# A change to a kernel

A Trainium2 kernel in raw Bass. Each change is traced through the code before it is run; then its result is given, and at the end why.

## The inputs

From the reference program:

~~~python
kernel_name = 'mk_metaformer_d2_conv_nhwc512_r4_8b817d'
~~~

The reference program's inputs, by name, type and shape:

~~~text
x: float32 [16, 16, 16, 128]
L0_conv_kernel: float32 [3, 3, 16, 128]
L0_conv_bias: float32 [128]
L0_ffn_W_router: float32 [128, 32]
L0_ffn_b_router: float32 [32]
L0_ffn_W_up: float32 [8, 128, 341]
L0_ffn_b_up: float32 [8, 341]
L0_ffn_W_down: float32 [32, 341, 128]
L0_ffn_b_down: float32 [32, 128]
L1_conv_qkv_w: float32 [384, 128]
L1_conv_qkv_b: float32 [384]
L1_conv_bias_table: float32 [225, 16]
L1_ffn_gate_w: float32 [8, 128]
L1_ffn_w1: float32 [8, 384, 128]
L1_ffn_w3: float32 [8, 384, 128]
L1_ffn_w2: float32 [8, 128, 384]
~~~

## The kernel

This version passes the check below. Parts that the changes do not touch are left out, as marked.

~~~python
from contextlib import ExitStack, contextmanager
import concourse.bass as bass
from concourse import mybir
F32 = mybir.dt.float32
F16 = mybir.dt.float16
I32 = mybir.dt.int32
BF16 = mybir.dt.bfloat16
ALU = mybir.AluOpType
ACT = mybir.ActivationFunctionType
AX = mybir.AxisListType
P = 128
IMAGES, SIDE = 16, 16
TOKENS = IMAGES * SIDE * SIDE
TILES = TOKENS // P
BLOCKS = TILES // 4
PAD = SIDE + 2
TAPS = 9
EXPERTS_B, GROUPS_B = 32, 8
CAP = TOKENS // EXPERTS_B
FF_B = 341
CHUNKS_B = [(0, 128), (128, 128), (256, FF_B - 256)]
DOWN_B = [P, P, FF_B - 2 * P + 1]
ROW_B = P + EXPERTS_B
HEADS, HDIM, WIN = 16, 8, 64
SCALE = HDIM ** -0.5
CHUNKS_C = 4
EXPERTS_D, FF_D = 8, 384
CHUNKS_D = FF_D // P
PAIRS = 2 * TOKENS
WORD_D = 8
EARLY_D = 6
TILES_D = PAIRS // P + EXPERTS_D
RUN_D = TILES_D - 1
ROWS_D = 6
OUT_D = 6
X_AHEAD = 4
ID_SHIFT = 2048
RANK_DIGITS, DIGIT_BITS = 3, 10
STRIDES = [4 ** k for k in reversed(range(DIGIT_BITS // 2))]
SEG = TOKENS // 4
def constants():
# ... lines 42 to 65 left out
    parts["slot_hi"] = np.broadcast_to(np.tile(np.repeat(np.arange(8), 16), 2), (P, 8 * EXPERTS_B))
    parts["slot_lo"] = np.broadcast_to(np.repeat(np.arange(16), EXPERTS_B), (P, 16 * EXPERTS_B))
    def candidates(stride):
        return np.array([0, stride, 2 * stride, 0.5 - 3 * stride])
# ... lines 70 to 80 left out
def window_mask():
    import numpy as np
    region = np.zeros((SIDE, SIDE))
    cuts = (slice(0, -8), slice(-8, -4), slice(-4, None))
    for a, hs in enumerate(cuts):
        for b, ws in enumerate(cuts):
            region[hs, ws] = 3 * a + b
    win = region.reshape(2, 8, 2, 8).transpose(0, 2, 1, 3).reshape(2, 2, WIN)
    return (-100.0 * (win[:, :, :, None] != win[:, :, None, :])).astype(np.float32).reshape(2, P, WIN)
class Tally:
    def __init__(self):
        self.base, self.steps, self.i, self.per = 0, 0, None, 0
    def next(self):
        self.steps += 1
        return self.now()
    def now(self):
        if self.i is None:
            return self.base + self.steps
        return self.i * self.per + (self.base + self.steps)
    @contextmanager
    def loop(self, eng, rounds, per):
        self.base, self.steps = self.base + self.steps, 0
        with eng.Fori(0, rounds) as i:
            self.i, self.per = i, per
            yield i
            assert self.steps == per, (self.steps, per)
        self.base, self.steps, self.i = self.base + rounds * per, 0, None
def short_pipeline(n, parts):
    for k in range(n + max(lag for _, lag in parts)):
        for fn, lag in parts:
            if 0 <= k - lag < n:
                fn(k - lag)
def metaformer(nc, const_at, x, conv_w, conv_b, w_router, router_bias, w_up, up_bias, w_down,
               qkv_w, qk_bias, v_bias, rel_bias, mask, gate_w, w1, w3, w2, const, out):
    with ExitStack() as ctx:
        def sb(name, shape, dt=F32):
            return ctx.enter_context(nc.sbuf_tensor(name, shape, dt))
        def sem(name):
            return ctx.enter_context(nc.semaphore(name))
        def dram(name, shape, dt=F32):
            return nc.dram_tensor(name, shape, dt, kind="Internal").ap()
        psum = ctx.enter_context(nc.psum_tensor("psum", [P, 8, 512], F32))
# ... lines 123 to 132 left out
        def C(name):
            a, b = const_at[name]
            return cst[:, a:b]
# ... lines 136 to 160 left out
        xn = sb("xn", [P, 2, 4, P])
        xt = sb("xt", [P, 2, 512])
        conv_sb = sb("conv_sb", [P, TAPS, P])
        conv_bs = sb("conv_bs", [P, 1])
# ... lines 165 to 180 left out
        gw = sb("gw", [P, EXPERTS_D])
        w13_sb = sb("w13_sb", [P, EXPERTS_D, 2, FF_D])
        w2_sb = sb("w2_sb", [P, EXPERTS_D, CHUNKS_D, P])
        TE = [P, TILES, EXPERTS_D]
        lg = sb("lg", TE)
# ... lines 186 to 196 left out
        weight1, weight2 = weights[:, 0, :], weights[:, 1, :]
        weights_i = sb("weights_i", [P, 2, TILES])
        n_tile = sb("n_tile", [P, EXPERTS_D, TILES])
        n_run = sb("n_run", [P, EXPERTS_D, TILES])
# ... lines 201 to 212 left out
        PT = [P, 2 * TILES]
# ... lines 214 to 229 left out
        yx_d, at = shared(arena, at, [P, OUT_D, 2, P])
        w2_t, at = shared(arena, at, [P, 4, CHUNKS_D, P])
        w13_t, _ = shared(arena_b, 0, [P, 3, 2, FF_D])
        back1 = extra
        back2 = scratch[:, 0:TILES * P].rearrange("p (t c) -> p t c", c=P)
# ... lines 235 to 285 left out
        dve_seq = sem("dve_seq")
        dve_n = Tally()
        s_zero = sem("s_zero")
        s_pad = sem("s_pad")
        a_sqrt, b_sqrt, c_sqrt, d_sqrt = (sem(f"{s}_sqrt") for s in "abcd")
        a_var, b_var, c_var, d_var = (sem(f"{s}_var") for s in "abcd")
        a_xn = sem("a_xn")
        a_tr = sem("a_tr")
        a_pad = sem("a_pad")
        a_conv = sem("a_conv")
        a_relu = sem("a_relu")
        a_back = sem("a_back")
        a_res = sem("a_res")
        b_xn, b_tr, b_xt, b_logit = (sem(f"b_{s}") for s in ("xn", "tr", "xt", "logit"))
        b_tab = sem("b_tab")
        b_sub, b_exp, b_gate, b_gtab, b_gtr = (sem(f"b_{s}") for s in ("sub", "exp", "gate", "gtab", "gtr"))
        b_cnt, b_sum, b_tot, b_off, b_pos, b_ptr = (sem(f"b_{s}") for s in ("cnt", "sum", "tot", "off", "pos", "ptr"))
        b_oh, b_ohmm, b_ids, b_idt, b_idx, b_int, b_key, b_digit, b_cand, b_sign, b_won, b_higher, b_nsum = (
            sem(f"b_{s}") for s in ("oh", "ohmm", "ids", "idt", "idx", "int", "key", "digit", "cand", "sign", "won",
                                    "higher", "nsum"))
        b_xg, b_xgt, b_up, b_act, b_down, b_y = (
            sem(f"b_{s}") for s in ("xg", "xgt", "up", "act", "down", "y"))
        b_w = [sem(f"b_w{i}") for i in range(2)]
        b_gath = [sem(f"b_gath{i}") for i in range(4)]
        b_sc = [sem(f"b_sc{i}") for i in range(2)]
        b_init = sem("b_init")
        b_one = sem("b_one")
        b_ohhi, b_ohid = sem("b_ohhi"), sem("b_ohid")
        done = sem("done")
        c_ld = [sem(f"c_ld{i}") for i in range(4)]
        (c_sum, c_rel, c_one, c_xn, c_tr, c_xt, c_qkv, c_q, c_k, c_v, c_s, c_sb, c_mx, c_sub, c_exp, c_pt,
         c_pe, c_av, c_o, c_res, c_va, c_vb, c_qb, c_rs) = (sem(f"c_{s}") for s in (
             "sum", "rel", "one", "xn", "tr", "xt", "qkv", "q", "k", "v", "s", "sb", "mx", "sub", "exp",
             "pt", "pe", "av", "o", "res", "va", "vb", "qb", "rs"))
        (d_xn, d_tr, d_xt, d_log, d_dm, d_ex, d_sel, d_pre, d_map, d_oh, d_ohp, d_oht, d_inv, d_idx) = (
            sem(f"d_{s}") for s in ("xn", "tr", "xt", "log", "dm", "ex", "sel", "pre", "map", "oh", "ohp", "oht",
                                    "inv", "idx"))
        d_tab = sem("d_tab")
        d_lane = sem("d_lane")
        d_wt, d_wi, d_ximg, d_xback = (sem(f"d_{n}") for n in ("wt", "wi", "ximg", "xback"))
        c_st = sem("c_st")
        f_scaled = sem("f_scaled")
        e_tr, e_xt, e_h1, e_h3, e_silu, e_act, e_yp, e_y, e_w, e_w2 = (
            sem(f"e_{s}") for s in ("tr", "xt", "h1", "h3", "silu", "act", "yp", "y", "w", "w2"))
        e_ld = [sem(f"e_ld{i}") for i in range(ROWS_D)]
        e_st = [sem(f"e_st{i}") for i in range(OUT_D)]
        f_back = [sem(f"f_back{i}") for i in range(BLOCKS)]
        f_sum = sem("f_sum")
        x_v = x.rearrange("(t p) c -> p t c", p=P)
        out_v = out.rearrange("(t p) c -> p t c", p=P)
        block = ctx.enter_context(nc.Block())
        CONV_LOADS = [(conv_sb[:], conv_w.rearrange("p (t c) -> p t c", t=TAPS)), (conv_bs[:], conv_b)]
        LOADS = [(cst[:, P:], const[:, P:]), (wr_sb[:], w_router), (br_sb[:], router_bias.partition_broadcast(P)),
                 (bu_sb[:], up_bias),
                 (wqkv[:], qkv_w), (qkb[:], qk_bias), (vb_sb[:], v_bias.partition_broadcast(P)), (rel[:, 0, :], rel_bias),
                 (rel[:, 1, :], rel_bias), (msk[:], mask.rearrange("h p j -> p h j")), (gw[:], gate_w),
                 (w13_sb[:, :, 0, :], w1), (w13_sb[:, :, 1, :], w3), (w2_sb[:], w2)]
        def reload(queue, src, dst):
            src_v = src.rearrange("(t p) c -> p t c", p=P)
            for c in range(4):
                queue.dma_start(dst[:, 8 * c:8 * c + 8], src_v[:, 8 * c:8 * c + 8]).then_inc(c_ld[c], 16)
        def tile_experts(engine):
            words = nc.values_load_multi_w_load_instructions(packed_i[0:1, :], engines=(engine,),
                                                             min_val=0, max_val=8 ** WORD_D - 1)[1]
            return lambda t: (words[t // WORD_D] >> (3 * (t % WORD_D))) & 7
        @block.sync
        def _(sp):
            for c in range(4):
                sp.dma_start(x_tok[:, 8 * c:8 * c + 8, :], x_v[:, 8 * c:8 * c + 8, :]).then_inc(ld_x[c], 16)
            for dst, src in LOADS:
                sp.dma_start(dst, src).then_inc(ld_w, 16)
            sp.wait_ge(s_zero, 1)
            for c in range(4):
                sp.dma_start(y_odd.rearrange("(p line) c -> p (line c)", p=P)[:, 1024 * c:1024 * (c + 1)],
                             zeros[:]).then_inc(b_init, 16)
            tab_v = table.rearrange("(t p) c -> p t c", p=P)
            for n in range(BLOCKS):
                sp.wait_ge(b_xn, n + 1)
                sp.dma_start(tab_v[:, 4 * n:4 * n + 4, 0:P], xn[:, 1]).then_inc(b_tab, 16)
            sp.wait_ge(a_res, BLOCKS)
            y_windows = y_even.rearrange("(t win line col) k -> line win col t k", win=2, line=8, col=8)
            for r in range(8):
                for w in range(2):
                    at = 16 * r + 8 * w
                    sp.dma_start(y_windows[r, w], x_tok[at:at + 8]).then_inc(b_init, 16)
            sp.wait_ge(b_gate, 1)
# ... lines 372 to 396 left out
            for b in range(OUT_D):
                sp.wait_ge(e_st[b], 16 * len(range(b, RUN_D, OUT_D)))
            for n in range(BLOCKS):
                for k, dst in enumerate((back1, back2)):
# ... lines 401 to 407 left out
        def _(pool):
# ... lines 409 to 415 left out
            def fetch(e):
                nc.gpsimd.indirect_dma_start(
                    out=rows_b[:, e // 4 % 4, e % 4, :], out_offset=None, in_=table[:, :],
                    in_offset=bass.IndirectOffsetOnAxis(ap=idx[:, e:e + 1], axis=0),
                    bounds_check=last_row, oob_is_err=True,
                ).then_inc(b_gath[e // 4 % 4], 16)
            def add_rows(e):
                pool.wait_ge(b_y, e // 4 + 1)
                if e > 1:
                    pool.wait_ge(b_sc[e % 2], 16 * (e // 2))
                nc.gpsimd.indirect_dma_start(
                    out=(y_even, y_odd)[e % 2][:, :],
                    out_offset=bass.IndirectOffsetOnAxis(ap=idx_w[:, e:e + 1], axis=0),
                    in_=y_b[:, e // 4 % 2, e % 4, :], in_offset=None, bounds_check=last_row,
                    oob_is_err=True, compute_op=ALU.add,
                ).then_inc(b_sc[e % 2], 16)
            LAG = 3
# ... lines 433 to 445 left out
            def value_bias(t):
                pool.wait_ge(c_xn, t + 1)
                xs = x_tok[:, t:t + 1, :]
                nc.gpsimd.tensor_tensor(xs, xs, vb_sb[:].unsqueeze(1), ALU.add).then_inc(c_vb, 1)
            def values(t):
                pool.wait_ge(c_va, t + 1)
                if t > 1:
                    pool.wait_ge(c_av, t - 1)
                nc.gpsimd.tensor_tensor(
                    v_x[:, t % 2, :, :, :, 0:HDIM].rearrange("p w a h d -> p (w a) h d"),
                    extra[:, t:t + 1, :].rearrange("p o (a d) -> p (o a) d", d=HDIM).unsqueeze(2)
                    .to_broadcast([P, 16, 2, HDIM]),
                    C("half").unsqueeze(1).unsqueeze(3).to_broadcast([P, 16, 2, HDIM]), ALU.mult).then_inc(c_v, 1)
            def minus_peak(t):
                pool.wait_ge(c_mx, t + 1)
                v = score[:, t % 2, :].rearrange("p (h j) -> p h j", j=WIN)
                nc.gpsimd.tensor_tensor(v, v, peak[:, t % 2, :].unsqueeze(2).to_broadcast([P, HEADS, WIN]),
                                        ALU.subtract).then_inc(c_sub, 1)
            def residual(t):
                pool.wait_ge(c_o, t + 1)
                pool.wait_ge(c_vb, t + 1)
                xs = x_tok[:, t:t + 1, :]
                nc.gpsimd.tensor_tensor(xs, xs, att[:, t % 2:t % 2 + 1, :], ALU.add).then_inc(c_res, 1)
# ... lines 469 to 479 left out
            def gather(t):
                if ROWS_D <= t < ROWS_D + X_AHEAD:
                    pool.wait_ge(e_tr, t - ROWS_D + 1)
                if t >= ROWS_D + X_AHEAD:
                    pool.wait_ge(e_yp, t - ROWS_D - X_AHEAD + 1)
                nc.gpsimd.indirect_dma_start(
                    out=rows_d[:, t % ROWS_D, :], out_offset=None, in_=normed[:, :],
                    in_offset=bass.IndirectOffsetOnAxis(ap=gather_i[:, t:t + 1], axis=0),
                    bounds_check=last_token, oob_is_err=True).then_inc(e_ld[t % ROWS_D], 16)
            def scatter(t):
                pool.wait_ge(e_y, t + 1)
                nc.gpsimd.indirect_dma_start(
                    out=results[:, :],
                    out_offset=bass.IndirectOffsetOnAxis(ap=dest_i[:, t:t + 1], axis=0),
                    in_=yx_d[:, t % OUT_D, 0, :], in_offset=None, bounds_check=last_result,
                    oob_is_err=True).then_inc(e_st[t % OUT_D], 16)
            AHEAD = 6
            for t in range(AHEAD):
                gather(t)
            pool.wait_ge(d_idx, 2)
            for t in range(RUN_D):
                if t + AHEAD < RUN_D:
                    gather(t + AHEAD)
                if t > 0:
                    scatter(t - 1)
            scatter(RUN_D - 1)
        @block.vector
        def _(dve):
            def stats_of(tiles):
                for t in range(tiles.start, tiles.stop):
                    ins = nc.vector.bn_stats(stats[:, t, :], x_tok[:, t, :])
                ins.then_inc(dve_seq, 1)
                dve.wait_ge(dve_seq, dve_n.next())
# ... lines 513 to 526 left out
            def inverse_root(tiles, sqrt_done, n):
                dve.wait_ge(sqrt_done, n)
                nc.vector.reciprocal(rstd[:, tiles], std[:, tiles]).then_inc(dve_seq, 1)
                dve.wait_ge(dve_seq, dve_n.next())
            def norm(dst, t):
                return nc.vector.tensor_scalar(dst, x_tok[:, bass.ds(t, 1), :], mean[:, bass.ds(t, 1)],
                                               rstd[:, bass.ds(t, 1)], ALU.subtract, ALU.mult)
            def block_variance(n, var_ready, eps):
                tiles = slice(4 * n, 4 * n + 4)
                stats_of(tiles)
                variance(tiles, var_ready, eps)
            def block_norm(n, slot, sqrt_done, ready):
                inverse_root(slice(4 * n, 4 * n + 4), sqrt_done, n + 1)
                for k in range(4):
                    ins = norm(xn[:, slot, k, :], 4 * n + k)
                ins.then_inc(ready, 1)
            def variance_a(n):
                if n % 2 == 0:
                    dve.wait_ge(ld_x[n // 2], 16)
                block_variance(n, a_var, 1e-6)
            def norm_a(n):
                if n > 0:
                    dve.wait_ge(a_tr, n)
                block_norm(n, 0, a_sqrt, a_xn)
            def residual(n):
                dve.wait_ge(a_back, n + 1)
                dve.wait_ge(a_xn, n + 1)
                xs = x_tok[:, 4 * n:4 * n + 4, :]
                nc.vector.tensor_tensor(xs, psum[:, 4 + n % 2, :].rearrange("p (t c) -> p t c", c=P), xs,
                                        ALU.add).then_inc(a_res, 1)
            def variance_b(n):
                dve.wait_ge(a_res, n + 1)
                block_variance(n, b_var, 1e-5)
            def norm_b(n):
                if n > 0:
                    dve.wait_ge(b_tr, n)
                    dve.wait_ge(b_tab, 16 * n)
                block_norm(n, 1, b_sqrt, b_xn)
# ... lines 565 to 592 left out
            def banks(row):
                return row.rearrange("p (a n) -> p a n", a=2)
# ... lines 595 to 601 left out
            def rank_rounds(d):
# ... lines 603 to 618 left out
                dve.wait_ge(b_cand, len(STRIDES) * (d + 1) + d + 1)
                nc.vector.tensor_scalar(thr_digit[:, bass.ds(d, 1)], cand[:, 0:1], -1.0, None,
                                        ALU.add).then_inc(dve_seq, 1)
                dve_n.next()
# ... lines 623 to 625 left out
            with dve_n.loop(dve, RANK_DIGITS - 1, len(STRIDES) + 3) as d:
# ... lines 627 to 630 left out
                dve.wait_ge(b_digit, RANK_DIGITS)
                nc.vector.scalar_tensor_tensor(key[:], key[:], cand[:, 0:1], digit16[:, bass.ds(d + 1, 1)],
                                               ALU.is_equal, ALU.mult).then_inc(dve_seq, 1)
                dve_n.next()
# ... lines 635 to 681 left out
            with dve.Fori(0, TILES // 4) as i:
                for k in range(4):
                    u, b = 4 * i + k, k
                    dve.wait_ge(b_ohmm, u + 1)
                    nc.vector.tensor_tensor(oh_hi[:, b], hi16[:, bass.ds(u, 1), :].rearrange("p o (h e) -> p (o h) e", h=2)
                                            .unsqueeze(2).to_broadcast([P, 2, 8, 16]),
                                            slot_hi[:], ALU.is_equal).then_inc(b_ohhi, 1)
                    nc.vector.tensor_tensor(oh_lo[:, b], lo16[:, bass.ds(u, 1), :].to_broadcast([P, 16, EXPERTS_B]),
                                            slot_lo[:], ALU.is_equal).then_inc(b_oh, 1)
            dve.wait_ge(b_ohmm, 4 + TILES)
# ... lines 692 to 713 left out
            def group_rows(g):
                dve.wait_ge(b_xg, g + 1)
                if g > 1:
                    dve.wait_ge(b_up, 3 * g - 3)
                nc.vector.tensor_copy(xt[:, g % 2, :], psum[:, g % 2, :]).then_inc(b_xgt, 1)
            group_rows(0)
            for g in range(GROUPS_B):
# ... lines 721 to 731 left out
            def heads(ap):
                return ap.rearrange("p (h j) -> p h j", j=WIN)
# ... lines 734 to 740 left out
            def chunk(c):
                return slice(8 * c, 8 * c + 8)
            def chunk_variance(c):
                dve.wait_ge(c_sum, c + 1)
                stats_of(chunk(c))
                variance(chunk(c), c_var, 1e-6)
            def chunk_scale(c):
                inverse_root(chunk(c), c_sqrt, c + 1)
                nc.vector.scalar_tensor_tensor(recentre[:, chunk(c)], mean[:, chunk(c)], -1.0, rstd[:, chunk(c)],
                                               ALU.mult, ALU.mult).then_inc(c_rs, 1)
            def later_chunks(t):
                if 2 < t <= CHUNKS_C + 1:
                    chunk_scale(t - 2)
                if 0 < t < CHUNKS_C:
                    chunk_variance(t)
# ... lines 756 to 760 left out
            def keys(t):
                b = t % 2
                dve.wait_ge(c_q, t + 1)
                dve.wait_ge(c_va, t + 1)
                if t > 1:
                    dve.wait_ge(c_s, t - 1)
                nc.vector.scalar_tensor_tensor(
                    k_x[:, b], psum[:, 1, P:2 * P].unsqueeze(1).to_broadcast([P, 4, P]), qkb[:, 1:2],
                    C("head_of_4").unsqueeze(2).to_broadcast([P, 4, P]),
                    ALU.add, ALU.mult).then_inc(c_k, 1)
            def add_bias(t):
                b = t % 2
                dve.wait_ge(c_s, t + 1)
                if t > 1:
                    dve.wait_ge(c_exp, t - 1)
                nc.vector.tensor_tensor(score[:, b, :].rearrange("p (q n) -> p q n", q=4),
                                        psum[:, 2:6, 0:4 * WIN],
                                        rel[:, b, :].rearrange("p (q n) -> p q n", q=4), ALU.add).then_inc(c_sb, 1)
            def find_peak(t):
                b = t % 2
                dve.wait_ge(c_sb, t + 1)
                nc.vector.tensor_reduce(peak[:, b, :], heads(score[:, b, :]), AX.X, ALU.max).then_inc(c_mx, 1)
            def normalize(t):
                b = t % 2
                dve.wait_ge(c_av, t + 1)
                if t > 1:
                    dve.wait_ge(c_res, t - 1)
                o = psum[:, 0, P:P + HEADS * (HDIM + 1)].rearrange("p (h d) -> p h d", d=HDIM + 1)
                nc.vector.reciprocal(inv_sum[:, b, :], o[:, :, HDIM]).then_inc(c_one, 1)
                dve.wait_ge(c_one, 2 + t + 1)
                nc.vector.tensor_tensor(att[:, b, :].rearrange("p (h d) -> p h d", d=HDIM), o[:, :, 0:HDIM],
                                        inv_sum[:, b, :].unsqueeze(2).to_broadcast([P, HEADS, HDIM]),
                                        ALU.mult).then_inc(c_o, 1)
            def tile_stats(t):
                dve.wait_ge(c_res, t + 1)
                nc.vector.bn_stats(stats[:, t:t + 1, :], x_tok[:, t:t + 1, :]).then_inc(c_st, 1)
            early, late = slice(0, 4 * EARLY_D), slice(4 * EARLY_D, TILES)
            def norm_block(n):
                dve.wait_ge(c_v, 4 * n + 4)
                for k in range(4):
                    ins = norm(extra[:, 4 * n + k:4 * n + k + 1, :], 4 * n + k)
                ins.then_inc(d_xn, 1)
            def early_norm(t):
                if t == early.stop - 1:
                    dve.wait_ge(c_st, early.stop)
                    variance(early, d_var, 1e-5)
                first = early.stop + 1
                if t == first:
                    inverse_root(early, d_sqrt, 1)
                if first <= t < first + EARLY_D:
                    norm_block(t - first)
# ... lines 812 to 818 left out
            def link(ins):
                ins.then_inc(dve_seq, 1)
                dve.wait_ge(dve_seq, dve_n.next())
            def wide(ap):
                return ap.unsqueeze(2).to_broadcast(TE)
# ... lines 824 to 830 left out
            def best(top_of, onehot):
                link(nc.vector.tensor_reduce(top_of[:], lg[:], AX.X, ALU.max))
                link(nc.vector.tensor_tensor(hit[:], lg[:], wide(top_of[:]), ALU.is_equal))
                link(nc.vector.tensor_tensor(hit[:], hit[:], rank8, ALU.mult))
                link(nc.vector.tensor_reduce(rank[:], hit[:], AX.X, ALU.max))
                link(nc.vector.tensor_tensor(onehot[:], rank8, wide(rank[:]), ALU.is_equal))
# ... lines 837 to 860 left out
            for k, onehot in enumerate((first, second)):
                link(nc.vector.tensor_tensor(hit[:], slot_f[:], onehot[:], ALU.mult))
                link(nc.vector.tensor_reduce(slot_of[:, k, :], hit[:], AX.X, ALU.add))
            link(nc.vector.tensor_copy(slot_i[:], slot_of[:]))
            pair_list = "p k t -> p (k t)"
            link(nc.vector.tensor_scalar(part_i[:], slot_i[:], P - 1, None, ALU.bitwise_and))
            link(nc.vector.tensor_copy(slot_lane[:], part_i[:].rearrange(pair_list)))
            link(nc.vector.tensor_scalar(part_i[:], slot_i[:], 7, None, ALU.arith_shift_right))
            link(nc.vector.tensor_copy(slot_tile[:], part_i[:].rearrange(pair_list)))
            for k in range(2):
                pairs = slice(TILES * k, TILES * (k + 1))
                n_p = [P, TILES, TILES_D]
                nc.vector.tensor_tensor(oh_tile[:, pairs, :], tile_no_b[:].unsqueeze(1).to_broadcast(n_p),
                                        slot_tile[:, pairs].unsqueeze(2).to_broadcast(n_p),
                                        ALU.is_equal).then_inc(d_oh, 1)
                nc.vector.tensor_tensor(oh_lane[:, pairs, :], lane_b[:].unsqueeze(1).to_broadcast([P, TILES, P]),
                                        slot_lane[:, pairs].unsqueeze(2).to_broadcast([P, TILES, P]),
                                        ALU.is_equal).then_inc(d_lane, 1)
            link(nc.vector.tensor_tensor(past[:], C("tile_no").unsqueeze(2).to_broadcast([P, TILES_D, EXPERTS_D]),
                                         end_tile[:].unsqueeze(1).to_broadcast([P, TILES_D, EXPERTS_D]), ALU.is_ge))
            link(nc.vector.tensor_reduce(tile_e[:], past[:], AX.X, ALU.add))
            link(nc.vector.tensor_scalar(tile_e[:], tile_e[:], float(EXPERTS_D - 1), None, ALU.min))
            link(nc.vector.tensor_tensor(digits[:], tile_e[:].rearrange("p (n d) -> p n d", d=WORD_D),
                                         C("digit").unsqueeze(1).to_broadcast([P, TILES_D // WORD_D, WORD_D]),
                                         ALU.mult))
            link(nc.vector.tensor_reduce(packed[:], digits[:], AX.X, ALU.add))
            nc.vector.tensor_copy(packed_i[:], packed[:]).then_inc(d_map, 1)
            dve.wait_ge(d_inv, 1)
            link(nc.vector.tensor_copy(pair_f[:], psum[:, 4, 0:TILES_D]))
            link(nc.vector.scalar_tensor_tensor(pair_f[:], psum[:, 4, TILES_D:2 * TILES_D], float(P), pair_f[:],
                                                ALU.mult, ALU.add))
            link(nc.vector.tensor_scalar(gather_i[:], pair_f[:], float(TOKENS - P), None, ALU.add))
            nc.vector.tensor_scalar(gather_i[:], gather_i[:], TOKENS - 1, None, ALU.bitwise_and).then_inc(d_idx, 1)
            link(nc.vector.scalar_tensor_tensor(dest_f[:], pair_f[:], 0.0, C("spare_row"), ALU.is_equal, ALU.mult))
            link(nc.vector.tensor_tensor(dest_f[:], dest_f[:], pair_f[:], ALU.add))
            link(nc.vector.tensor_scalar(dest_i[:], dest_f[:], float(-P), None, ALU.add))
            nc.vector.tensor_scalar(dest_row[:], dest_i[:], 7 * 8, 1, ALU.bitwise_and, ALU.logical_shift_left)
            link(nc.vector.tensor_scalar(dest_win[:], dest_i[:], WIN, 3, ALU.bitwise_and, ALU.arith_shift_right))
            link(nc.vector.tensor_scalar(dest_i[:], dest_i[:], (1 << 15) - P + 7, None, ALU.bitwise_and))
            link(nc.vector.tensor_tensor(dest_row[:], dest_row[:], dest_win[:], ALU.bitwise_or))
            nc.vector.tensor_tensor(dest_i[:], dest_i[:], dest_row[:], ALU.bitwise_or).then_inc(d_idx, 1)
            dve.wait_ge(d_wi, 1)
            link(nc.vector.tensor_copy(weights_i[:].rearrange("p k t -> p (k t)"), psum[:, 7, 0:2 * TILES]))
            dve.wait_ge(d_map, 1)
            expert_of = tile_experts(mybir.EngineType.DVE)
            def tile_weights(t):
                nc.vector.tensor_copy(w13_t[:, t % 3], w13_sb[:, bass.ds(expert_of(t), 1), :, :]
                                      .rearrange("p e k h -> p (e k) h")).then_inc(e_w, 1)
            def down_weights(t):
                if t > 3:
                    dve.wait_ge(e_yp, t - 3)
                nc.vector.tensor_copy(w2_t[:, t % 4], w2_sb[:, bass.ds(expert_of(t), 1), :, :]
                                      .rearrange("p e k h -> p (e k) h")).then_inc(e_w2, 1)
            def product(t):
                b = t % 3
                dve.wait_ge(e_silu, t + 1)
                dve.wait_ge(e_h3, t + 1)
                if t > 2:
                    dve.wait_ge(e_yp, t - 2)
                nc.vector.tensor_tensor(act_d[:, b, :], silu_d[:, b, :], psum[:, 4 + b, 0:FF_D],
                                        ALU.mult).then_inc(e_act, 1)
            for t in range(3):
                tile_weights(t)
            for t in range(2):
                down_weights(t)
            for t in range(RUN_D):
                product(t)
                if t + 3 < RUN_D:
                    tile_weights(t + 3)
                if t + 2 < RUN_D:
                    down_weights(t + 2)
            dve.wait_ge(d_xback, 16)
            for n in range(BLOCKS):
                dve.wait_ge(f_back[n], 16 * 2)
                for t in range(4 * n, 4 * n + 4):
                    ins = nc.vector.scalar_tensor_tensor(x_tok[:, t, :], back1[:, t, :], weights_i[:, 0, t:t + 1],
                                                         x_tok[:, t, :], ALU.mult, ALU.add)
                link(ins)
                dve.wait_ge(f_scaled, n + 1)
                tiles = slice(4 * n, 4 * n + 4)
                nc.vector.tensor_tensor(x_tok[:, tiles, :], x_tok[:, tiles, :], back2[:, tiles, :],
                                        ALU.add).then_inc(f_sum, 1)
        @block.scalar
        def _(act):
            act.dma_start(ident, const[:, 0:P]).then_inc(ld_ident, 16)
            for dst, src in CONV_LOADS:
                act.dma_start(dst, src).then_inc(ld_conv, 16)
            def chunk_root(c):
                act.wait_ge(c_var, c + 1)
                nc.scalar.activation(std[:, 8 * c:8 * c + 8], var_eps[:, 8 * c:8 * c + 8],
                                     ACT.Sqrt).then_inc(c_sqrt, 1)
            def later_roots(t):
                if 1 < t <= CHUNKS_C:
                    chunk_root(t - 1)
            def block_root(n, var_ready, sqrt_done):
                act.wait_ge(var_ready, n + 1)
                nc.scalar.activation(std[:, 4 * n:4 * n + 4], var_eps[:, 4 * n:4 * n + 4],
                                     ACT.Sqrt).then_inc(sqrt_done, 1)
            def pad(n):
                if n == 0:
                    act.wait_ge(s_pad, 1)
                act.wait_ge(a_tr, n + 1)
                nc.scalar.copy(xpad[:, 2 * n:2 * n + 2, 1:SIDE + 1, 1:SIDE + 1],
                               psum[:, 0, :].rearrange("p (n a c) -> p n a c", n=2, a=SIDE)).then_inc(a_pad, 1)
            def relu(n):
                if n == 0:
                    act.wait_ge(ld_conv, 16 * len(CONV_LOADS))
                act.wait_ge(a_conv, n + 1)
                if n > 1:
                    act.wait_ge(a_back, n - 1)
                nc.scalar.activation(conv_t[:, n % 2, :], psum[:, 2 + n % 2, :], ACT.Relu,
                                     bias=conv_bs[:, 0:1]).then_inc(a_relu, 1)
            def evac_b(n):
                act.wait_ge(b_tr, n + 1)
                if n > 1:
                    act.wait_ge(b_logit, n - 1)
                nc.scalar.copy(xt[:, n % 2, :], psum[:, 1, :]).then_inc(b_xt, 1)
            short_pipeline(BLOCKS, [(lambda n: block_root(n, a_var, a_sqrt), 0), (pad, 0), (relu, 2),
                                    (lambda n: block_root(n, b_var, b_sqrt), 4), (evac_b, 5)])
# ... lines 980 to 995 left out
            with act.Fori(0, TILES // 4) as i:
                for k in range(4):
# ... lines 998 to 1000 left out
                    nc.scalar.activation(oh_id[:, b].rearrange("p h a e -> p (h a e)"),
                                         oh_hi[:, b].rearrange("p h a e -> p (h a e)"), ACT.Copy,
                                         scale=cst[:, bass.ds(token0 + u, 1)]).then_inc(b_ohid, 1)
            act.wait_ge(b_one, 1)
            for g in range(GROUPS_B):
# ... lines 1006 to 1017 left out
            def norm_tile(t):
                if t % 8 == 0:
                    act.wait_ge(c_rs, t // 8 + 1)
                if t > 1:
                    act.wait_ge(c_tr, t - 1)
                nc.scalar.activation(xn[:, t % 2, 0, :], x_tok[:, t, :], ACT.Identity, bias=recentre[:, t:t + 1],
                                     scale=rstd[:, t:t + 1]).then_inc(c_xn, 1)
            def evac_normed(t):
                act.wait_ge(c_tr, t + 1)
                if t > 1:
                    act.wait_ge(c_qkv, t - 1)
                nc.scalar.copy(xt[:, t % 2, 0:P], psum[:, 0, 0:P]).then_inc(c_xt, 1)
            def evac_query_value(t):
                act.wait_ge(c_qkv, t + 1)
                if t > 1:
                    act.wait_ge(c_s, t - 1)
                nc.scalar.activation(q_t[:, t % 2, :], psum[:, 1, 0:P], ACT.Identity, bias=qb_scaled[:, 0:1],
                                     scale=SCALE).then_inc(c_q, 1)
                nc.scalar.copy(extra[:, t, :], psum[:, 1, 2 * P:3 * P]).then_inc(c_va, 1)
            def exponent(t):
                b = t % 2
                act.wait_ge(c_sub, t + 1)
                if t > 1:
                    act.wait_ge(c_pt, 2 * t - 2)
                nc.scalar.activation(prob[:, b, :], score[:, b, :], ACT.Exp).then_inc(c_exp, 1)
            def evac_prob(t):
                b = t % 2
                if t > 1:
                    act.wait_ge(c_av, t - 1)
                for h in range(2):
                    act.wait_ge(c_pt, 2 * t + h + 1)
                    nc.scalar.copy(prob_t[:, b, 512 * h:512 * h + 512], psum[:, 6 + h, :]).then_inc(c_pe, 1)
            def evac_block(n):
                act.wait_ge(d_tr, n + 1)
                nc.scalar.copy(xt[:, n % 2, :], psum[:, 3 + n % 2, :]).then_inc(d_xt, 1)
            def early_block(t):
                if t == 4 * EARLY_D + 3:
                    act.wait_ge(d_var, 1)
                    nc.scalar.activation(std[:, 0:4 * EARLY_D], var_eps[:, 0:4 * EARLY_D],
                                         ACT.Sqrt).then_inc(d_sqrt, 1)
                if t == TILES - 1:
                    evac_block(0)
            def late_root():
                act.wait_ge(d_var, 2)
                nc.scalar.activation(std[:, 4 * EARLY_D:], var_eps[:, 4 * EARLY_D:], ACT.Sqrt).then_inc(d_sqrt, 1)
            act.sem_inc(d_xt, 2)
            short_pipeline(TILES, [(norm_tile, 0), (evac_query_value, 2), (evac_normed, 1), (later_roots, 0),
                                   (exponent, 5), (evac_prob, 6), (early_block, 6)])
            for n in range(1, BLOCKS):
                if n == EARLY_D - 1:
                    late_root()
                evac_block(n)
            act.wait_ge(d_dm, 1)
            nc.scalar.activation(ratio[:], ratio[:], ACT.Exp).then_inc(d_ex, 1)
            for k in range(2):
                pairs = slice(TILES * k, TILES * (k + 1))
                act.wait_ge(d_oh, k + 1)
                nc.scalar.activation(oh_value[:, pairs, 0, :], oh_tile[:, pairs, :], ACT.Copy,
                                     scale=C("partition")).then_inc(d_ohp, 1)
            def first_rows(t):
                act.wait_ge(e_tr, t + 1)
                nc.scalar.copy(yx_d[:, (t - X_AHEAD) % OUT_D, 1, :], psum[:, 7 * (t % 2), P:2 * P]).then_inc(e_xt, 1)
            def silu(t):
                act.wait_ge(e_h1, t + 1)
                if t > 2:
                    act.wait_ge(e_act, t - 2)
                nc.scalar.activation(silu_d[:, t % 3, :], psum[:, 1 + t % 3, 0:FF_D], ACT.Silu).then_inc(e_silu, 1)
            def evac_y(t):
                act.wait_ge(e_yp, t + 1)
                if t >= OUT_D:
                    act.wait_ge(e_st[t % OUT_D], 16 * (t // OUT_D))
                n = 2 * P if t + X_AHEAD < RUN_D else P
                nc.scalar.copy(yx_d[:, t % OUT_D].rearrange("p k c -> p (k c)")[:, 0:n],
                               psum[:, 7 * (t % 2), 0:n]).then_inc(e_y, 1)
            for t in range(X_AHEAD):
                first_rows(t)
            for t in range(2):
                silu(t)
            for t in range(RUN_D):
                if t + 2 < RUN_D:
                    silu(t + 2)
                evac_y(t)
            for n in range(BLOCKS):
                act.wait_ge(f_back[n], 16 * 2)
                for t in range(4 * n, 4 * n + 4):
                    ins = nc.scalar.activation(back2[:, t, :], back2[:, t, :], ACT.Copy, scale=weights_i[:, 1, t:t + 1])
                ins.then_inc(f_scaled, 1)
        @block.tensor
        def _(pe):
            def transpose(dst, src):
                return nc.tensor.transpose(dst, src, ident)
            def transpose_a(n):
                pe.wait_ge(a_xn, n + 1)
                if n == 0:
                    pe.wait_ge(ld_ident, 16)
                if n > 0:
                    pe.wait_ge(a_pad, n)
                for k in range(4):
                    ins = transpose(psum[:, 0, P * k:P * (k + 1)], xn[:, 0, k, :])
                ins.then_inc(a_tr, 1)
            def convolve(n):
                if n == 0:
                    pe.wait_ge(ld_conv, 16 * len(CONV_LOADS))
                pe.wait_ge(a_pad, n + 1)
                if n > 1:
                    pe.wait_ge(a_relu, n - 1)
                for tap in range(TAPS):
                    dy, dx = tap // 3, tap % 3
                    ins = nc.tensor.matmul(psum[:, 2 + n % 2, :], conv_sb[:, tap, :],
                                           xpad[:, 2 * n:2 * n + 2, dy:dy + SIDE, dx:dx + SIDE],
                                           start=tap == 0, stop=tap == TAPS - 1)
                ins.then_inc(a_conv, 1)
            def transpose_back(n):
                pe.wait_ge(a_relu, n + 1)
                if n > 1:
                    pe.wait_ge(a_res, n - 1)
                for k in range(4):
                    ins = transpose(psum[:, 4 + n % 2, P * k:P * (k + 1)], conv_t[:, n % 2, P * k:P * (k + 1)])
                ins.then_inc(a_back, 1)
            def transpose_b(n):
                pe.wait_ge(b_xn, n + 1)
                if n > 0:
                    pe.wait_ge(b_xt, n)
                for k in range(4):
                    ins = transpose(psum[:, 1, P * k:P * (k + 1)], xn[:, 1, k, :])
                ins.then_inc(b_tr, 1)
            def route(n):
                if n == 0:
                    pe.wait_ge(ld_w, 16 * len(LOADS))
                pe.wait_ge(b_xt, n + 1)
                for k in range(4):
                    t = 4 * n + k
                    ins = nc.tensor.matmul(psum[:, 6 + t // 16, EXPERTS_B * (t % 16):EXPERTS_B * (t % 16 + 1)],
                                           xt[:, n % 2, P * k:P * (k + 1)], wr_sb[:], start=True, stop=True)
                ins.then_inc(b_logit, 1)
            short_pipeline(BLOCKS, [(transpose_a, 0), (transpose_b, 5), (convolve, 1), (transpose_back, 2),
# ... lines 1154 to 1173 left out
            def higher(d):
                pe.wait_ge(b_higher, d + 1)
                nc.tensor.matmul(psum[:, 3, 4:5], same16[:], n_higher[:], start=True, stop=True,
                                 skip_group_check=True).then_inc(b_nsum, 1)
# ... lines 1178 to 1207 left out
            def group_rows(g):
                pe.wait_ge(b_gath[g % 4], 64 * (g // 4) + 64)
                if g > 1:
                    pe.wait_ge(b_xgt, g - 1)
                for k in range(4):
                    ins = transpose(psum[:, g % 2, P * k:P * (k + 1)], rows_b[:, g % 4, k, 0:P])
                ins.then_inc(b_xg, 1)
            def group_up(g):
                pe.wait_ge(b_xgt, g + 1)
                pe.wait_ge(b_w[g % 2], 32 * (g // 2 + 1))
                for c, (f, n) in enumerate(CHUNKS_B):
                    if g > 0:
                        pe.wait_ge(b_act, 3 * g - 2 + c)
                    nc.tensor.matmul(psum[0:n, 2 + c, :], wu_sb[:, g % 2, f:f + n], xt[:, g % 2, :], start=True,
                                     stop=True).then_inc(b_up, 1)
            def group_down(g):
# ... lines 1224 to 1239 left out
            def products(t):
# ... lines 1241 to 1244 left out
                for k in range(2):
                    nc.tensor.matmul(psum[:, 1, P * k:P * (k + 1)], wqkv[:, P * k:P * (k + 1)], xt[:, b, 0:P],
                                     start=True, stop=True)
                for w in range(2):
                    for h in range(2):
                        o = psum[WIN * h:WIN * h + WIN, 1, 2 * P + WIN * w:2 * P + WIN * (w + 1)]
                        cols = slice(2 * P + WIN * h, 2 * P + WIN * (h + 1))
                        ins = nc.tensor.matmul(o, xt[:, b, WIN * w:WIN * (w + 1)], wqkv[:, cols], start=True, stop=True)
                ins.then_inc(c_qkv, 1)
            def transpose_normed(t):
                pe.wait_ge(c_xn, t + 1)
                if t > 0:
                    pe.wait_ge(c_xt, t)
                if t > 6:
                    pe.wait_ge(c_o, t - 6)
                transpose(psum[:, 0, 0:P], xn[:, t % 2, 0, :]).then_inc(c_tr, 1)
# ... lines 1261 to 1273 left out
            def transpose_prob(t):
                pe.wait_ge(c_exp, t + 1)
                for h in range(2):
                    if t > 0:
                        pe.wait_ge(c_pe, 2 * t + h - 1)
                    for k in range(4):
                        at = 512 * h + P * k
                        ins = transpose(psum[:, 6 + h, P * k:P * (k + 1)], prob[:, t % 2, at:at + P])
                    ins.then_inc(c_pt, 1)
# ... lines 1283 to 1297 left out
            def gate_block(n):
                if n == 0:
                    pe.wait_ge(c_sb, TILES)
                if n < BLOCKS:
                    pe.wait_ge(d_xn, n + 1)
                    pe.wait_ge(d_xt, n + 1)
                    for k in range(4):
                        ins = transpose(psum[:, 3 + n % 2, P * k:P * (k + 1)], extra[:, 4 * n + k, :])
                    ins.then_inc(d_tr, 1)
                if n > 0:
                    pe.wait_ge(d_xt, 2 + n)
                    for k in range(4):
                        t = 4 * (n - 1) + k
                        ins = nc.tensor.matmul(psum[:, 2, EXPERTS_D * t:EXPERTS_D * (t + 1)],
                                               xt[:, (n - 1) % 2, P * k:P * (k + 1)], gw[:], start=True, stop=True)
                    ins.then_inc(d_log, 1)
            def early_gate(t):
                if t >= TILES - 3:
                    gate_block(t - (TILES - 3))
            short_pipeline(TILES, [(products, 2), (transpose_normed, 1), (transpose_prob, 6), (scores, 3),
                                   (weigh_values, 7), (early_gate, 7)])
            for n in range(3, BLOCKS + 1):
                gate_block(n)
            pe.wait_ge(d_sel, 1)
            flat = chosen[:].rearrange("p t e -> p (t e)")
            nc.tensor.matmul(psum[:, 3, 0:256], tri_b[:], flat, start=True, stop=True)
            nc.tensor.matmul(psum[:, 3, 256:512], ones_b[:], flat, start=True, stop=True).then_inc(d_pre, 1)
            pe.wait_ge(d_wt, 1)
            nc.tensor.matmul(psum[:, 7, 0:2 * TILES], C("to_window"), weights[:].rearrange("p k t -> p (k t)"),
                             start=True, stop=True).then_inc(d_wi, 1)
            for j in range(2 * TILES):
                if j % TILES == 0:
                    pe.wait_ge(d_lane, j // TILES + 1)
                    pe.wait_ge(d_oht, j // TILES + 1)
                    pe.wait_ge(d_ohp, j // TILES + 1)
                ins = nc.tensor.matmul(psum[:, 4, 0:2 * TILES_D], oh_lane[:, j, :],
                                       oh_value[:, j].rearrange("p a n -> p (a n)"), start=j == 0,
                                       stop=j == 2 * TILES - 1)
            ins.then_inc(d_inv, 1)
            pe.wait_ge(d_map, 1)
            pe.wait_ge(d_idx, 2)
            def rows_t(t):
                pe.wait_ge(e_ld[t % ROWS_D], 16 * (t // ROWS_D + 1))
                if t == 1:
                    pe.wait_ge(e_w, 1)
                if 2 <= t < X_AHEAD + 2:
                    pe.wait_ge(e_xt, t - 1)
                if t >= X_AHEAD + 2:
                    pe.wait_ge(e_y, t - X_AHEAD - 1)
                ins = transpose(psum[:, 7 * (t % 2), P:2 * P], rows_d[:, t % ROWS_D, :])
                if t < X_AHEAD:
                    ins.then_inc(e_tr, 1)
            def up(t):
                b = t % 3
                x_t = yx_d[:, (t - X_AHEAD) % OUT_D, 1, :]
                pe.wait_ge(e_w, t + 1)
                if t < X_AHEAD:
                    pe.wait_ge(e_xt, t + 1)
                else:
                    pe.wait_ge(e_y, t - X_AHEAD + 1)
                if t > 2:
                    pe.wait_ge(e_silu, t - 2)
                for c in range(0, FF_D, P):
                    ins = nc.tensor.matmul(psum[:, 1 + b, c:c + P], w13_t[:, b, 0, c:c + P], x_t,
                                           start=True, stop=True)
                ins.then_inc(e_h1, 1)
                if t > 2:
                    pe.wait_ge(e_act, t - 2)
                for c in range(0, FF_D, P):
                    ins = nc.tensor.matmul(psum[:, 4 + b, c:c + P], w13_t[:, b, 1, c:c + P], x_t,
                                           start=True, stop=True)
                ins.then_inc(e_h3, 1)
            def down(t):
                pe.wait_ge(e_w2, t + 1)
                pe.wait_ge(e_act, t + 1)
                if t > 1:
                    pe.wait_ge(e_y, t - 1)
                for k in range(CHUNKS_D):
                    ins = nc.tensor.matmul(psum[:, 7 * (t % 2), 0:P], act_d[:, t % 3, P * k:P * (k + 1)],
                                           w2_t[:, t % 4, k, :], start=k == 0, stop=k == CHUNKS_D - 1)
                ins.then_inc(e_yp, 1)
            for t in range(X_AHEAD):
                rows_t(t)
            for t in range(2):
                up(t)
            for t in range(RUN_D):
                if t + 2 < RUN_D:
                    up(t + 2)
                if t + X_AHEAD < RUN_D:
                    rows_t(t + X_AHEAD)
                down(t)
_IN_NAMES = ["x", "conv_w", "conv_b", "w_router", "b_router", "w_up", "b_up", "w_down",
             "qkv_w", "qk_bias", "v_bias", "rel_bias", "mask", "gate_w", "w1", "w3", "w2", "const"]
def lay_out(inputs):
    import numpy as np
    a = {k: np.asarray(v) for k, v in inputs.items()}
    k = a["L0_conv_kernel"]
    width = k.shape[2]
    conv = np.zeros((P, TAPS, P), k.dtype)
    for g in range(P // width):
        s = slice(g * width, (g + 1) * width)
        conv[s, :, s] = k.reshape(TAPS, width, P)[:, :, s].transpose(1, 0, 2)
    up = a["L0_ffn_W_up"]
    b_up = np.zeros((GROUPS_B, 3 * P), up.dtype)
    b_up[:, :FF_B] = a["L0_ffn_b_up"]
    down = np.zeros((EXPERTS_B, 3 * P, P), up.dtype)
    down[:, :FF_B] = a["L0_ffn_W_down"]
    down[:, FF_B] = a["L0_ffn_b_down"]
    w0 = np.stack(np.meshgrid(np.arange(8), np.arange(8), indexing="ij")).reshape(2, -1)
    rel = w0[:, :, None] - w0[:, None, :] + 7
    rel = rel[0] * 15 + rel[1]
    bias = a["L1_conv_bias_table"][rel].transpose(0, 2, 1)
    qb = a["L1_conv_qkv_b"]
    w2 = a["L1_ffn_w2"]
    v_cols = np.arange(P).reshape(HEADS // 2, 2, HDIM).transpose(1, 0, 2).ravel()
    qkv_cols = np.concatenate([np.arange(2 * P), 2 * P + v_cols])
    return {
# ... lines 1415 to 1429 left out
        "w3": a["L1_ffn_w3"].transpose(2, 0, 1),
        "w2": w2.transpose(2, 0, 1).reshape(CHUNKS_D, P, EXPERTS_D, P).transpose(1, 2, 0, 3),
    }
def kernel(**inputs):
    import numpy as _np
    import concourse.bacc as _bacc
    from concourse import mybir as _mybir
    from concourse.bass_utils import run_bass_kernel_spmd as _run
    nc = _bacc.Bacc("TRN2", target_bir_lowering=False, num_devices=1)
# ... lines 1439 to 1441 left out
    for name in _IN_NAMES:
        a = _np.ascontiguousarray(laid[name])
        arrays[f"in_{name}_dram"] = a
        args.append(nc.dram_tensor(f"in_{name}_dram", a.shape, _mybir.dt.from_np(a.dtype), kind="ExternalInput").ap())
    args.append(nc.dram_tensor("out_0_dram", (TOKENS, P), F32, kind="ExternalOutput").ap())
# ... lines 1447 to 1450 left out
~~~

## The check

Each version is built for the chip and then run in the instruction-level simulator with its race detector on. The run must end, and the outputs must be finite and agree with the reference within bounds. A version can fail by a data race, a semaphore race, a deadlock, NaN or inf, wrong values, a read of memory that it has not written, or a refusal by the build. The simulator fills memory that was never written with NaN and refuses most reads of bytes that still belong to an earlier tile. The race detector takes semaphore waits and drains, with what follows from them, as order. Queue order serves between TensorE's matmuls and transposes, except in the row-tile case below; on another engine it does not order a compute instruction's write after an earlier compute instruction's read, whatever the distance. It also counts as data races, when nothing orders them, two engines on one PSUM bank and 32-partition quadrant, reads included; two matmuls from different row tiles of one tiling mode into one bank and quadrant; and two Pool instructions in which different Q7 cores both read or both write the same 16 partitions, the cores being counted from each operand's start partition. A wait on an engine's compute instruction covers its earlier compute instructions. Most reads of SBUF or PSUM bytes last written under another tensor's name are refused, padding included.

## Change 1, to the kernel above

~~~diff
--- before.py
+++ after.py
@@ -325,8 +325,8 @@
         d_wt, d_wi, d_ximg, d_xback = (sem(f"d_{n}") for n in ("wt", "wi", "ximg", "xback"))
         c_st = sem("c_st")
         f_scaled = sem("f_scaled")
-        e_tr, e_xt, e_h1, e_h3, e_silu, e_act, e_yp, e_y, e_w, e_w2 = (
-            sem(f"e_{s}") for s in ("tr", "xt", "h1", "h3", "silu", "act", "yp", "y", "w", "w2"))
+        e_tr, e_xt, e_h1, e_h3, e_silu, e_act, e_yp, e_y, e_w, d_wout = (
+            sem(f"e_{s}") for s in ("tr", "xt", "h1", "h3", "silu", "act", "yp", "y", "w", "wout"))
         e_ld = [sem(f"e_ld{i}") for i in range(ROWS_D)]
         e_st = [sem(f"e_st{i}") for i in range(OUT_D)]
         f_back = [sem(f"f_back{i}") for i in range(BLOCKS)]
@@ -900,17 +900,8 @@
             link(nc.vector.tensor_tensor(dest_row[:], dest_row[:], dest_win[:], ALU.bitwise_or))
             nc.vector.tensor_tensor(dest_i[:], dest_i[:], dest_row[:], ALU.bitwise_or).then_inc(d_idx, 1)
             dve.wait_ge(d_wi, 1)
-            link(nc.vector.tensor_copy(weights_i[:].rearrange("p k t -> p (k t)"), psum[:, 7, 0:2 * TILES]))
-            dve.wait_ge(d_map, 1)
-            expert_of = tile_experts(mybir.EngineType.DVE)
-            def tile_weights(t):
-                nc.vector.tensor_copy(w13_t[:, t % 3], w13_sb[:, bass.ds(expert_of(t), 1), :, :]
-                                      .rearrange("p e k h -> p (e k) h")).then_inc(e_w, 1)
-            def down_weights(t):
-                if t > 3:
-                    dve.wait_ge(e_yp, t - 3)
-                nc.vector.tensor_copy(w2_t[:, t % 4], w2_sb[:, bass.ds(expert_of(t), 1), :, :]
-                                      .rearrange("p e k h -> p (e k) h")).then_inc(e_w2, 1)
+            nc.vector.tensor_copy(weights_i[:].rearrange("p k t -> p (k t)"), psum[:, 7, 0:2 * TILES]).then_inc(d_wout, 1)
+            dve.wait_ge(d_wout, 1)
             def product(t):
                 b = t % 3
                 dve.wait_ge(e_silu, t + 1)
@@ -919,16 +910,8 @@
                     dve.wait_ge(e_yp, t - 2)
                 nc.vector.tensor_tensor(act_d[:, b, :], silu_d[:, b, :], psum[:, 4 + b, 0:FF_D],
                                         ALU.mult).then_inc(e_act, 1)
-            for t in range(3):
-                tile_weights(t)
-            for t in range(2):
-                down_weights(t)
             for t in range(RUN_D):
                 product(t)
-                if t + 3 < RUN_D:
-                    tile_weights(t + 3)
-                if t + 2 < RUN_D:
-                    down_weights(t + 2)
             dve.wait_ge(d_xback, 16)
             for n in range(BLOCKS):
                 dve.wait_ge(f_back[n], 16 * 2)
@@ -1077,6 +1060,20 @@
             def first_rows(t):
                 act.wait_ge(e_tr, t + 1)
                 nc.scalar.copy(yx_d[:, (t - X_AHEAD) % OUT_D, 1, :], psum[:, 7 * (t % 2), P:2 * P]).then_inc(e_xt, 1)
+            act.wait_ge(d_map, 1)
+            expert_of = tile_experts(mybir.EngineType.Activation)
+            def tile_weights(t):
+                if t > 2:
+                    act.wait_ge(e_h3, t - 2)
+                e = expert_of(t)
+                nc.scalar.copy(w13_t[:, t % 3], w13_sb[:, bass.ds(e, 1), :, :]
+                               .rearrange("p e k h -> p (e k) h")).then_inc(e_w, 1)
+            def down_weights(t):
+                if t > 3:
+                    act.wait_ge(e_yp, t - 3)
+                e = expert_of(t)
+                nc.scalar.copy(w2_t[:, t % 4], w2_sb[:, bass.ds(e, 1), :, :]
+                               .rearrange("p e k h -> p (e k) h")).then_inc(e_w, 1)
             def silu(t):
                 act.wait_ge(e_h1, t + 1)
                 if t > 2:
@@ -1091,11 +1088,17 @@
                                psum[:, 7 * (t % 2), 0:n]).then_inc(e_y, 1)
             for t in range(X_AHEAD):
                 first_rows(t)
+                if t < 3:
+                    tile_weights(t)
+                    down_weights(t)
             for t in range(2):
                 silu(t)
             for t in range(RUN_D):
                 if t + 2 < RUN_D:
                     silu(t + 2)
+                if t + 3 < RUN_D:
+                    tile_weights(t + 3)
+                    down_weights(t + 3)
                 evac_y(t)
             for n in range(BLOCKS):
                 act.wait_ge(f_back[n], 16 * 2)
@@ -1339,7 +1342,7 @@
             def rows_t(t):
                 pe.wait_ge(e_ld[t % ROWS_D], 16 * (t // ROWS_D + 1))
                 if t == 1:
-                    pe.wait_ge(e_w, 1)
+                    pe.wait_ge(d_wout, 1)
                 if 2 <= t < X_AHEAD + 2:
                     pe.wait_ge(e_xt, t - 1)
                 if t >= X_AHEAD + 2:
@@ -1350,7 +1353,7 @@
             def up(t):
                 b = t % 3
                 x_t = yx_d[:, (t - X_AHEAD) % OUT_D, 1, :]
-                pe.wait_ge(e_w, t + 1)
+                pe.wait_ge(e_w, 2 * t + 1)
                 if t < X_AHEAD:
                     pe.wait_ge(e_xt, t + 1)
                 else:
@@ -1368,7 +1371,7 @@
                                            start=True, stop=True)
                 ins.then_inc(e_h3, 1)
             def down(t):
-                pe.wait_ge(e_w2, t + 1)
+                pe.wait_ge(e_w, 2 * t + 2)
                 pe.wait_ge(e_act, t + 1)
                 if t > 1:
                     pe.wait_ge(e_y, t - 1)
~~~

### Trace

1. The diff, hunk by hunk.
 - Semaphores: `e_w2` goes and `d_wout` (named "e_wout") arrives; the count is unchanged.
 - DVE: the `weights_i` copy increments `d_wout` instead of going through `link`; the `d_map` wait, the register load and both weight copies go.
 - DVE loop: only `product(t)` remains.
 - ACT: waits `d_map`, loads the expert words, and gains `tile_weights` (`w13_t`, slot t%3) and `down_weights` (`w2_t`, slot t%4), both incrementing `e_w`.
 - ACT order: copies 0..2 follow `first_rows(0..2)`; copies t+3 follow `silu(t+2)`.
 - PE: `rows_t(1)` waits `d_wout` 1, `up` waits `e_w` 2t+1, `down` waits `e_w` 2t+2.

2. Semaphore arithmetic. ACT issues tile 0, down 0, tile 1, down 1, tile 2, down 2, then pair t+3 in trip t. Tile t is therefore increment 2t+1 and down t is 2t+2. Prologue: `up(0)` asks 1; trip 0: `down(0)` asks 2. Middle: `up(35)` asks 71, tile 35's number, issued in ACT trip 32. Last: TILES_D is 64+8=72 and RUN_D is 71, so `up(70)` asks 141 and `down(70)` asks 142; the last pair is issued at t=67, giving 142 in all. One engine makes every increment, in queue order, so no other increment can meet a wait. The counts agree.

3. Does the loss of one `link` upset `dve_seq`? `link` performs one increment and one `dve_n.next()`; both disappear together. The later `link(ins)` in the final blocks waits for a number lower by one against a count lower by one. `d_wout` has one increment, waited for at 1 by DVE and PE. Consistent.

4. Slot reuse in `w13_t`. Tile 3 overwrites slot 0, read by `up(0)`. `act.wait_ge(e_h3, t - 2)` asks 1, incremented by the last matmul of `up(0)`, which reads `w13_t[:, 0, 1]`; the `e_h1` matmuls came earlier on TensorE, whose matmuls complete in program order according to the Trainium skill's TensorE page. Tile 35 waits for 33, that is `up(32)`, the same slot 2. Tile 70 waits for 68, that is `up(67)`, slot 1. The write after the earlier ACT write is ordered too, since that `up` first waited for the earlier copy.

5. Slot reuse in `w2_t`. Down 4 overwrites slot 0 and waits `e_yp` 1, which is `down(0)`. Down 70 waits for 67, `down(66)`, slot 2 in both cases. Down 3 has no wait, but slot 3 has no earlier user under this name.

6. Can the new ACT order deadlock? In the prologue, PE runs `rows_t(0)`, then `rows_t(1)` needs `d_wout`, which DVE gives after `d_wi`, already issued earlier on PE. `rows_t(2)` needs `e_xt` 1 and `rows_t(3)` needs 2; ACT gives these between copies that wait for nothing. `up(0)` and `up(1)` need `e_w` 1 and 3. Then `silu(0)` and `silu(1)` proceed.
 Trip 0: `silu(2)` needs `up(2)`, which needs `e_w` 5, already given. Tile 3 needs `e_h3` 1, from the prologue. `evac_y(0)` needs `down(0)`: `e_w` 2, `e_act` 1.
 Trip t≥1: `silu(t+2)` needs `up(t+2)`, whose `e_w` 2t+5 came in ACT trip t-1 and whose `e_y` need is at most t-1. Down t+3 needs `e_yp` t, that is `down(t-1)`, which PE issues before `up(t+2)`. That one needs `e_w` 2t, `e_act` t and `e_y` t-2, all earlier. At t=67 this means `e_yp` 67 from `down(66)`, ahead of `up(69)`. `product(t)` needs `e_silu` t+1, given two trips before, and `e_h3` t+1. No cycle exists.

7. First writes into the arenas. `w13_t` and `w2_t` share bytes with earlier tensors, whose offsets are partly left out (`shared`). Could ACT write sooner than DVE was allowed to? ACT's tile 0 follows `first_rows(0)`, which waits `e_tr` 1. That comes from `rows_t(0)`, which PE reaches after `d_inv`'s matmuls, after `d_map` and after `pe.wait_ge(d_idx, 2)`. `d_idx` 2 covers every DVE instruction before the `d_wi` wait, and the `d_wi` matmul itself precedes on PE. ACT's own earlier reads, such as `oh_tile` into `oh_value`, were awaited by PE through `d_ohp`. The new point is later in every chain than the old one, so earlier users stay ordered.

8. Bank 7. DVE reads `psum[:, 7, 0:2 * TILES]` for `weights_i`; the next writer is `rows_t(1)`. Formerly `e_w` 1 proved the read done; now `e_w` is ACT's and would not. The substituted `pe.wait_ge(d_wout, 1)` hangs on the very copy that reads. `rows_t(0)` uses bank 0. Bank 4, read by DVE into `pair_f`, is covered by `d_idx` 2 before `up(0)`.

9. Who else leaned on the removed ordering? ACT reads `weights_i` only in the final `back2` scaling; by then `silu` has waited for `e_act`, from products later on DVE than that copy. DVE reads it after its own `d_wout` wait. The final loads into `extra` and `scratch` follow all `e_st`, hence all `e_y`; the last weight copies precede those and were consumed by PE before the corresponding `e_yp`.

10. Source readiness on ACT. `w13_sb` and `w2_sb` arrive under `ld_w`. PE waits for all LOADS in `route(0)`, and ACT later waits `b_logit` in `evac_b`, so it is ordered after the load. `packed_i` is read after `act.wait_ge(d_map, 1)`; TILES_D/8 gives nine words, and `t // WORD_D` reaches 8. Is `d_map` reached? DVE increments it before its `d_inv` wait, with ACT's `d_ohp` work already ahead of the new wait.

11. Legality. ScalarE reads and writes SBUF, per the Trainium skill's SBUF page; the operands are [P,2,384] and [P,3,128] on both sides, on 128 partitions. `tile_experts` takes the engine as a parameter, and nothing else on ACT prints a heavy register user. Copy of fp32 through ScalarE passes values with at most the destination's rounding. A hidden use of `e_w2` cannot be excluded, but no printed line has one.

12. Weighing. No fault was reached. The riskiest new access is ACT's overwrite of `w13_t` slot t%3, closed by `act.wait_ge(e_h3, t - 2)`; next is bank 7, closed by `d_wout`. The forecast is a pass.

Verdict before the run: it passes the check (chance of passing: 90 in 100).

### Result

The version passed the check. It also gave the right result on a Trainium2 chip.

## Why change 1 passed

A near version failed with a data race:

~~~text
PsumBankConflict: PSUM bank conflict (core 0): PE WRITE(psum) and the earlier DVE READ(psum) both use PSUM bank 7, partitions 0-31, and nothing orders them: the earlier instruction is DVE instruction #876 and engine PE is only synchronized with DVE instructions through #875.
Prior Instruction I-2560 : DVE TensorCopy wait:S[d_wi]>=1 out=[dt.float32@weights_i_set:[[64, 128], [1, 64]]] in=[dt.float32@psum_set+3584:[[4096, 128], [1, 64]]]  update:S[dve_seq]++1
[cut]
~~~

From that version to this one:

~~~diff
--- before.py
+++ after.py
@@ -326,6 +326,6 @@
         c_st = sem("c_st")
         f_scaled = sem("f_scaled")
-        e_tr, e_xt, e_h1, e_h3, e_silu, e_act, e_yp, e_y, e_w, e_w2 = (
-            sem(f"e_{s}") for s in ("tr", "xt", "h1", "h3", "silu", "act", "yp", "y", "w", "w2"))
+        e_tr, e_xt, e_h1, e_h3, e_silu, e_act, e_yp, e_y, e_w, d_wout = (
+            sem(f"e_{s}") for s in ("tr", "xt", "h1", "h3", "silu", "act", "yp", "y", "w", "wout"))
         e_ld = [sem(f"e_ld{i}") for i in range(ROWS_D)]
         e_st = [sem(f"e_st{i}") for i in range(OUT_D)]
@@ -901,5 +901,6 @@
             nc.vector.tensor_tensor(dest_i[:], dest_i[:], dest_row[:], ALU.bitwise_or).then_inc(d_idx, 1)
             dve.wait_ge(d_wi, 1)
-            link(nc.vector.tensor_copy(weights_i[:].rearrange("p k t -> p (k t)"), psum[:, 7, 0:2 * TILES]))
+            nc.vector.tensor_copy(weights_i[:].rearrange("p k t -> p (k t)"), psum[:, 7, 0:2 * TILES]).then_inc(d_wout, 1)
+            dve.wait_ge(d_wout, 1)
             def product(t):
                 b = t % 3
@@ -1073,5 +1074,5 @@
                 e = expert_of(t)
                 nc.scalar.copy(w2_t[:, t % 4], w2_sb[:, bass.ds(e, 1), :, :]
-                               .rearrange("p e k h -> p (e k) h")).then_inc(e_w2, 1)
+                               .rearrange("p e k h -> p (e k) h")).then_inc(e_w, 1)
             def silu(t):
                 act.wait_ge(e_h1, t + 1)
@@ -1342,5 +1343,5 @@
                 pe.wait_ge(e_ld[t % ROWS_D], 16 * (t // ROWS_D + 1))
                 if t == 1:
-                    pe.wait_ge(e_w, 1)
+                    pe.wait_ge(d_wout, 1)
                 if 2 <= t < X_AHEAD + 2:
                     pe.wait_ge(e_xt, t - 1)
@@ -1353,5 +1354,5 @@
                 b = t % 3
                 x_t = yx_d[:, (t - X_AHEAD) % OUT_D, 1, :]
-                pe.wait_ge(e_w, t + 1)
+                pe.wait_ge(e_w, 2 * t + 1)
                 if t < X_AHEAD:
                     pe.wait_ge(e_xt, t + 1)
@@ -1371,5 +1372,5 @@
                 ins.then_inc(e_h3, 1)
             def down(t):
-                pe.wait_ge(e_w2, t + 1)
+                pe.wait_ge(e_w, 2 * t + 2)
                 pe.wait_ge(e_act, t + 1)
                 if t > 1:
~~~

The riskiest place is PSUM bank 7. DVE reads `psum[:, 7, 0:2 * TILES]` into `weights_i`, and the next writer there is the transpose of `rows_t(1)` on TensorE, since `7 * (t % 2)` is 7 at t = 1. In the original kernel `pe.wait_ge(e_w, 1)` protected the read: `e_w` was incremented by DVE's first weight copy, which came after the `weights_i` copy on DVE.

Moving the weight copies to ScalarE makes `e_w` a ScalarE count, so the same wait no longer proves that the `weights_i` copy on DVE is done. The near version kept it. Its message names the pair: a PE write and the earlier DVE read, DVE instruction #876, shown as I-2560 with `update:S[dve_seq]++1`, while PE was synchronized only through #875.

The passing version increments `d_wout` on that copy, and `rows_t(1)` has `pe.wait_ge(d_wout, 1)`. The rule comes from the message and from the Trainium skill's PSUM page: two engines on one bank and quadrant must be ordered, and a collision raises a hardware error. The near version on a chip was not run. The passing version also gave the right result on a chip.

The trace in hindsight. The forecast was right. Step 8 decided it: it names the `weights_i` read, the writer `rows_t(1)` and the `d_wout` wait, the very pair of the near version's message.

Step 7 is false in "later in every chain than the old one". ACT's tile 0 follows `rows_t(0)`, which does not wait for `d_wout`, so it is not ordered after the `weights_i` copy as the old DVE copy was. The conclusion survives, since that copy touches only `weights_i` and bank 7.

Step 7 also leaned on the partly printed `shared`, and step 11 on no hidden use of `e_w2`. The pass settles both for the check.

To carry over. When work that increments a semaphore moves to another engine, check each kept wait on it for a second fact it proved about the old engine, such as an earlier PSUM read being finished.
